# A change to a kernel

A Trainium2 kernel in raw Bass. Each change is traced through the code before it is run; then its result is given, and at the end why.

## The inputs

The reference program's inputs, by name, type and shape:

~~~text
x: float32 [8, 128, 512]
itok_B_0_23: int32 [8]
L0_cond_W: float32 [512, 512]
L0_cond_b: float32 [512]
L0_cond_lora_As: float32 [32, 512, 16]
L0_cond_lora_Bs: float32 [32, 16, 512]
L0_ffn_base_w: float32 [512, 512]
L0_ffn_base_b: float32 [512]
L0_ffn_A: float32 [64, 512]
L0_ffn_B: float32 [16, 512, 64]
L0_ffn_router_w: float32 [16, 512]
~~~

## The kernel

This version passes the check below. Parts that the changes do not touch are left out, as marked.

~~~python
from contextlib import ExitStack
import concourse.bass as bass
from concourse import mybir
F32 = mybir.dt.float32
F32R = mybir.dt.float32r
I32 = mybir.dt.int32
ALU = mybir.AluOpType
ACT = mybir.ActivationFunctionType
AX_X = mybir.AxisListType.X
P = 128
NT = 8
D = 512
KC = D // P
R = 16
RH = 64
E = 16
SMALL = RH + E
W2N = D + SMALL
MVN = R + W2N
MVA = MVN + R
W2H = W2N // 2
MVH = MVN // 2
BANK = 512
GN = E * RH
GC = GN // P
GH = GC // 2
SLOTS = 32
AL = 2 * KC * R
LORA_SCALE = 2.0
DELTA_SCALE = 0.5
TOPW_EPS = 1e-6
HR = 4 * R
HT = HR + 2
NB = 3
FOLDS = (1, 0, 2, 3)
W_LEFT, W_RIGHT = slice(0, D // 2), slice(D // 2, D)
W2_LEFT, W2_RIGHT = slice(D, D + W2H), slice(D + W2H, D + W2N)
WARM_UP = 17
ACT_TABLES = 2
def adaln_ffn_kernel(nc, x_t, x_n, w_cat, tables, slots, b1, b2, experts, out):
    with ExitStack() as ctx:
        def sb(name, shape, dt=F32):
            return ctx.enter_context(nc.sbuf_tensor(name, shape, dt))
        def bank(name, shape=(P, D)):
            return ctx.enter_context(nc.psum_tensor(name, list(shape), F32))
        def sem(name):
            return ctx.enter_context(nc.semaphore(name))
        xt_raw = sb("xt_raw", [P, NT, KC * P])
        xn = sb("xn", [P, NT, D])
        w_raw_all = sb("w_raw_all", [P, KC * (D + W2N)])
# ... lines 51 to 74 left out
        e_lo = sb("e_lo", [P, GC, D], F32R)
        x_hi = sb("x_hi", [P, 2, KC, P], F32R)
        x_lo = sb("x_lo", [P, 2, KC, P], F32R)
        ident = sb("ident", [P, P])
        ones = sb("ones", [P, P], F32R)
        zeros = e_hi[:, 0, 0:2 * P]
        h_stack = sb("h_stack", [P, HT])
        ht = sb("ht", [HT, 2, P], F32R)
        h_first = sb("h_first", [P, P])
        ht_first_hi = sb("ht_first_hi", [P, P], F32R)
        ht_first_lo = sb("ht_first_lo", [P, P], F32R)
        routed = sb("routed", [P, 2, SMALL])
        neg_max = sb("neg_max", [P, 1])
        probs = sb("probs", [P, E + 8])
        prob_sum = sb("prob_sum", [P, 1])
        top8 = sb("top8", [P, 8])
        den0 = sb("den0", [P, 1])
        den = sb("den", [P, 1])
        rden = sb("rden", [P, 1])
        weight_rows = w_raw_all[:, 0:NB * GC * P].rearrange("p (a j n) -> p a j n", a=NB, j=GC)
        hidden = w_raw_all[:, NB * GC * P:NB * (GC + 1) * P].rearrange("p (a n) -> p a n", a=NB)
        weight_cols = w_raw_all[RH:SMALL, NB * (GC + 1) * P:NB * (GC + 2) * P].rearrange(
            "p (a n) -> p a n", a=NB)
        g = exp_raw_all[:, 0:GC * P].rearrange("p (j n) -> p j n", j=GC)
        gt_hi = w_hi_all[:, 0:2 * GC * P].rearrange("p (a j n) -> p a j n", a=2, j=GC)
        gt_lo = w_lo_all[:, 0:2 * GC * P].rearrange("p (a j n) -> p a j n", a=2, j=GC)
        spill = nc.dram_tensor("spill", (NT, 2, GC, P), F32, kind="Internal").ap()
        pairs = [bank(f"pair{n}", (P, 2 * BANK)) for n in range(4)]
        ps_c = pairs[1]
        ps_b = pairs[2]
        ps_z = pairs[0:2]
        ps_d = [pairs[2][:, 0:BANK], pairs[2][:, BANK:]]
        ps_warm = pairs[3][:, BANK:BANK + 2 * P]
        ps_ht = pairs[3][0:HT, 0:P]
        ps_ht_first = pairs[3][:, 0:P]
        ps_rt = pairs[3][0:SMALL, P:2 * P]
        rest = pairs[3][:, BANK:BANK + E + 8]
        picked = pairs[3][:, BANK + 2 * E:BANK + 3 * E]
        ps_last = [ps_d[1][:, 0:D // 2], pairs[0][:, 0:D // 2]]
        def w2_cols(ps):
            return ps[:, BANK - W2H:BANK + W2H]
        a_cols = (slice(0, R), slice(MVN, MVA))
        z_lora = (BANK - MVH, BANK + MVH - R)
        z_small = (BANK - MVH + R, BANK - MVH)
        z_base = (z_small[0] + SMALL, z_small[1] + SMALL)
# ... lines 120 to 157 left out
        el_pool_done = sem("el_pool_done")
        el_done = sem("el_done")
        warm = sem("warm")
        pe_warm = sem("pe_warm")
        consts = sem("consts")
        low_row_set = sem("low_row_set")
        xh_done = sem("xh_done")
        lah_done = sem("lah_done")
        xl_early = sem("xl_early")
        x_done = sem("x_done")
        pe_first = sem("pe_first")
        pe_x = sem("pe_x")
        hh_done = sem("hh_done")
        hl_done = sem("hl_done")
        pe_ht = sem("pe_ht")
        ht_done = sem("ht_done")
        ht_first_done = sem("ht_first_done")
        pe_z = sem("pe_z")
        small_done = sem("small_done")
        max_done = sem("max_done")
        exp_done = sem("exp_done")
        top_done = sem("top_done")
        top_cut = sem("top_cut")
        rest_done = sem("rest_done")
        picked_done = sem("picked_done")
        den0_done = sem("den0_done")
        den_done = sem("den_done")
        rden_done = sem("rden_done")
        weights_done = sem("weights_done")
        pe_rt = sem("pe_rt")
        wc_done = sem("wc_done")
        rt_done = sem("rt_done")
        acc_done = sem("acc_done")
        g_done = sem("g_done")
        gh_done = sem("gh_done")
        gl_done = sem("gl_done")
# ... lines 194 to 197 left out
        def _(sp):
            def load_w(k):
                sp.dma_start(w_raw[:, k, :], w_cat[k]).then_inc(in_w[k], 16)
# ... lines 201 to 208 left out
            for t in range(NT - ACT_TABLES):
                slot = sp.value_load(slot_row[0:1, t:t + 1], min_val=0, max_val=SLOTS - 1)
                src = tables[bass.ds(slot, 1), :, :].rearrange("o p n -> p (o n)")
                sp.dma_start(lora_raw[:, t, :], src).then_inc(in_lora, 16)
            def load_experts(q):
                js = slice(q * GC // 4, (q + 1) * GC // 4)
                sp.dma_start(exp_raw[:, js, :], experts[:, js, :]).then_inc(in_exp[q], 16)
            def load_residual(q):
                ts = slice(2 * q, 2 * q + 2)
                sp.dma_start(xn[:, ts, :], x_n[:, ts, :]).then_inc(in_xn[q], 16)
# ... lines 219 to 226 left out
            def stack_rows(t):
                for part, done, row in ((c_hi, ch_done, 0), (c_lo, cl_done, 2 * R)):
                    sp.wait_ge(done, 1)
                    sp.dma_start(c_stack[row:row + 2 * R, t, :].bitcast(F32),
                                 part[R * t:R * t + R, :].unsqueeze(1).to_broadcast([R, 2, W2N]).bitcast(F32)
                                 ).then_inc(stacked[t], 16)
# ... lines 233 to 240 left out
            def spread_routing(t):
                b = t % NB
                sp.wait_ge(wc_done, t + 1)
                sp.dma_start(spill[t].rearrange("a j n -> (a j) n"), weight_cols[:, b, :]).then_inc(spilled[b], 16)
                sp.wait_ge(rt_done, t + 1)
                sp.dma_start(hidden[RH:P, b, :], hidden[0:RH, b, :]).then_inc(doubled[b], 16)
                sp.wait_ge(spilled[b], 16 * (t // NB + 1))
                if t >= NB:
                    sp.wait_ge(g_done, 2 * (t - NB) + 2)
                for a in range(2):
                    sp.dma_start(weight_rows[a * RH:(a + 1) * RH, b, :, :],
                                 spill[t, a].partition_broadcast(RH)).then_inc(spread[b], 16)
            def store(t):
                sp.wait_ge(out_done, t + 1)
                sp.dma_start(out[t], xn[:, t, :]).then_inc(stored, 16)
# ... lines 256 to 275 left out
        def _(pool):
            pool.memset(ident[:, :], 0.0).then_inc(consts, 1)
            pool.wait_ge(consts, 1)
            pool.affine_select(out=ident[:, :], in_=ident[:, :], compare_op=ALU.not_equal, fill=1.0,
                               base=0, pattern=[[-1, P]], channel_multiplier=1).then_inc(consts, 1)
            pool.memset(ones[:, :].bitcast(F32), 1.0).then_inc(consts, 1)
            pool.memset(probs[:, E:E + 8], -1.0).then_inc(consts, 1)
            pool.memset(h_stack[:, HR:HT], 1.0).then_inc(consts, 1)
            pool.memset(h_first[:, :], 0.0).then_inc(consts, 1)
            def x_lo_part(t):
                par = t % 2
                pool.wait_ge(xh_done, t + 1)
                pool.tensor_tensor(x_lo[:, par].rearrange("p k n -> p (k n)"), xt_raw[:, t, :],
                                   x_hi[:, par].rearrange("p k n -> p (k n)").bitcast(F32),
                                   ALU.subtract).then_inc(x_done, 1)
            def lora_a_parts(t):
                cols = a_cols[t % 2]
                la = lora_raw[:, t, 0:KC * R].rearrange("p (k r) -> p k r", k=KC)
                pool.wait_ge(in_lora, 16 * NT)
                if t >= 2:
                    pool.wait_ge(pe_first, t - 1)
                pool.tensor_copy(p_hi[:, :, cols], la).then_inc(lah_done, 1)
                pool.wait_ge(lah_done, t + 1)
                pool.tensor_tensor(p_lo[:, :, cols], la, p_hi[:, :, cols].bitcast(F32),
                                   ALU.subtract).then_inc(x_done, 1)
            def split_experts_lo(q):
                js = slice(q * GC // 4, (q + 1) * GC // 4)
                pool.wait_ge(eh_done, q + 1)
                pool.tensor_tensor(e_lo[:, js, :], exp_raw[:, js, :], e_hi[:, js, :].bitcast(F32),
                                   ALU.subtract).then_inc(el_pool_done, 1)
            pool.wait_ge(ph_done, 1)
            lora_a_parts(0)
            lora_a_parts(1)
            x_lo_part(2)
            lora_a_parts(2)
            split_experts_lo(2)
            x_lo_part(3)
            lora_a_parts(3)
            split_experts_lo(3)
            for t in range(4, NT):
                x_lo_part(t)
                lora_a_parts(t)
        @block.scalar
        def _(act):
# ... lines 320 to 331 left out
            def x_hi_part(t):
                par = t % 2
                if t >= 2:
                    act.wait_ge(pe_x, t - 1)
                nc.scalar.activation(x_hi[:, par].rearrange("p k n -> p (k n)"), xt_raw[:, t, :],
                                     ACT.Copy).then_inc(xh_done, 1)
            def split_experts(q):
                js = slice(q * GC // 4, (q + 1) * GC // 4)
                act.wait_ge(in_exp[q], 16)
                nc.scalar.activation(e_hi[:, js, :], exp_raw[:, js, :], ACT.Copy).then_inc(eh_done, 1)
            def folded_hi(n):
                act.wait_ge(pe_p, n + 1)
                nc.scalar.activation(p_hi[:, FOLDS[n], R:MVN], w2_cols(pairs[FOLDS[n]]),
                                     ACT.Copy).then_inc(ph_done, 1)
            act.wait_ge(in_xt[0], 16)
            x_hi_part(0)
            x_hi_part(1)
            act.wait_ge(in_lora, 16 * NT)
            nc.scalar.activation(lb_hi[:, :, :].rearrange("p k (t r) -> p t k r", t=NT),
                                 lora_raw[:, :, KC * R:AL].rearrange("p t (k r) -> p t k r", k=KC),
                                 ACT.Copy).then_inc(lbh_done, 1)
            for n in range(KC):
                folded_hi(n)
# ... lines 355 to 357 left out
            act.wait_ge(bias_step, KC + 1)
            nc.scalar.activation(bp_hi[:, :], bias_part[:, :], ACT.Copy).then_inc(bph_done, 1)
            act.wait_ge(pe_c, 1)
            nc.scalar.activation(c_hi[:, :], w2_cols(ps_c), ACT.Copy).then_inc(ch_done, 1)
            def lora_first():
                z = z_lora[0]
                act.wait_ge(pe_first, 1)
                act.wait_ge(consts, 6)
                nc.scalar.activation(h_first[:, 0:R], ps_z[0][:, z:z + R], ACT.Copy,
                                     scale=LORA_SCALE).then_inc(hh_done, 1)
            def lora_first_t():
                act.wait_ge(pe_ht, 1)
                nc.scalar.activation(ht_first_hi[:, :], ps_ht_first, ACT.Copy).then_inc(ht_done, 1)
            h_parts = h_stack[:, 0:HR].rearrange("p (a r b) -> p a b r", a=2, b=2)
            def lora_hi(t):
                z = z_lora[t % 2]
                act.wait_ge(pe_first, t + 1)
                if t >= 2:
                    act.wait_ge(pe_ht, t)
                src = ps_z[t % 2][:, z:z + R].unsqueeze(1).to_broadcast([P, 2, R])
                nc.scalar.activation(h_parts[:, :, 0, :].bitcast(F32R), src, ACT.Copy, scale=LORA_SCALE).then_inc(hh_done, 1)
            def lora_t(t):
                act.wait_ge(pe_ht, t + 1)
                if t >= 3:
                    act.wait_ge(pe_z, t - 1)
                nc.scalar.activation(ht[:, t % 2, :], ps_ht, ACT.Copy).then_inc(ht_done, 1)
            def exps(t):
                act.wait_ge(small_done, t + 1)
                act.wait_ge(max_done, t + 1)
                if t >= 1:
                    act.wait_ge(picked_done, t)
                    act.wait_ge(den0_done, t)
                else:
                    act.wait_ge(consts, 6)
                nc.scalar.activation(probs[:, 0:E], routed[:, t % 2, RH:SMALL], ACT.Exp,
                                     bias=neg_max[:, 0:1],
                                     accum_out=prob_sum[:, 0:1]).then_inc(exp_done, 1)
            def routing_rows(t):
                b = t % NB
                act.wait_ge(pe_rt, t + 1)
                if t >= NB:
                    act.wait_ge(spilled[b], 16 * (t // NB))
                    act.wait_ge(g_done, 2 * (t - NB) + 2)
                nc.scalar.activation(weight_cols[:, b, :], ps_rt[RH:SMALL, :], ACT.Copy).then_inc(wc_done, 1)
                nc.scalar.activation(hidden[0:RH, b, :], ps_rt[0:RH, :], ACT.Copy).then_inc(rt_done, 1)
            def g_hi(t, half):
                js = slice(half * GH, (half + 1) * GH)
                act.wait_ge(g_done, 2 * t + half + 1)
                if t >= 2:
                    act.wait_ge(pe_d, t - 1)
                nc.scalar.activation(gt_hi[:, t % 2, js, :], g[:, js, :], ACT.Copy).then_inc(gh_done, 1)
            lora_first()
            split_experts(2)
            lora_first_t()
            act.wait_ge(pe_bias, 1)
            nc.scalar.activation(bias_hi[HR:HT, :], w2_cols(ps_b)[HR:HT, :], ACT.Copy).then_inc(bh_done, 1)
            act.wait_ge(in_xt[1], 16)
            x_hi_part(2)
            lora_hi(1)
            exps(0)
            lora_t(1)
            x_hi_part(3)
            split_experts(3)
            lora_hi(2)
            routing_rows(0)
            exps(1)
            lora_t(2)
            act.wait_ge(in_xt[2], 16)
            x_hi_part(4)
            lora_hi(3)
            routing_rows(1)
            exps(2)
            lora_t(3)
            g_hi(0, 0)
            g_hi(0, 1)
            lora_hi(4)
            routing_rows(2)
            exps(3)
            for t in range(NT - 1):
                if t + 5 < NT:
                    x_hi_part(t + 5)
                if t + 4 < NT:
                    lora_t(t + 4)
                g_hi(t + 1, 0)
                g_hi(t + 1, 1)
                if t + NB < NT:
                    routing_rows(t + NB)
                if t + 4 < NT:
                    exps(t + 4)
                if t + 5 < NT:
                    lora_hi(t + 5)
        @block.vector
        def _(dve):
            nc.vector.memset(zeros.bitcast(F32), 0.0).then_inc(warm, 1)
            nc.vector.memset(low_row[HR:HT, :], -1.0).then_inc(low_row_set, 1)
            dve.wait_ge(low_row_set, 1)
            nc.vector.memset(low_row[HR:HR + 1, :], 0.0).then_inc(low_row_set, 1)
            dve.wait_ge(in_w2_first, 16)
            nc.vector.tensor_copy(w_hi[:, 0, W2_LEFT], w_raw[:, 0, W2_LEFT]).then_inc(wh_first, 1)
            nc.vector.tensor_copy(w_hi[:, 0, W2_RIGHT], w_raw[:, 0, W2_RIGHT]).then_inc(wh_first, 1)
            dve.wait_ge(wh_first, 2)
            nc.vector.tensor_tensor(w_lo[:, 0, D:], w_raw[:, 0, D:], w_hi[:, 0, D:].bitcast(F32),
                                    ALU.subtract).then_inc(wl_first, 1)
            dve.wait_ge(wh_left, 1)
            dve.wait_ge(wh_done, 1)
            nc.vector.tensor_tensor(w_lo[:, 0, 0:D], w_raw[:, 0, 0:D], w_hi[:, 0, 0:D].bitcast(F32),
                                    ALU.subtract).then_inc(wl_done, 1)
            for k in range(1, KC):
                dve.wait_ge(in_w[k], 16)
                nc.vector.tensor_copy(w_hi[:, k, D:], w_raw[:, k, D:]).then_inc(wh_first, 1)
                dve.wait_ge(wh_first, k + 2)
                nc.vector.tensor_tensor(w_lo[:, k, D:], w_raw[:, k, D:], w_hi[:, k, D:].bitcast(F32),
                                        ALU.subtract).then_inc(wl_first, 1)
                dve.wait_ge(wh_done, k + 1)
                nc.vector.tensor_tensor(w_lo[:, k, 0:D], w_raw[:, k, 0:D], w_hi[:, k, 0:D].bitcast(F32),
                                        ALU.subtract).then_inc(wl_done, 1)
            def x_lo_early(t):
                dve.wait_ge(xh_done, t + 1)
                nc.vector.tensor_tensor(x_lo[:, t].rearrange("p k n -> p (k n)"), xt_raw[:, t, :],
                                        x_hi[:, t].rearrange("p k n -> p (k n)").bitcast(F32),
                                        ALU.subtract).then_inc(xl_early, 1)
            def bias_part_of(k):
                if k == 0:
                    dve.wait_ge(in_b, 32)
                    nc.vector.tensor_scalar(bias_part[:, :], w_raw[:, 0, D:], b1_col[:, 0:1], None,
                                            ALU.mult).then_inc(bias_step, 1)
                    dve.wait_ge(bias_step, 1)
                    nc.vector.tensor_tensor(bias_part[0:1, SMALL:], bias_part[0:1, SMALL:], b2_row[0:1, :],
# ... lines 486 to 491 left out
            def folded_lo(n):
                dve.wait_ge(ph_done, n + 1)
                m = FOLDS[n]
                nc.vector.tensor_tensor(p_lo[:, m, R:MVN], w2_cols(pairs[m]),
                                        p_hi[:, m, R:MVN].bitcast(F32), ALU.subtract).then_inc(pl_done, 1)
            def split_experts_lo(q):
                js = slice(q * GC // 4, (q + 1) * GC // 4)
                dve.wait_ge(eh_done, q + 1)
                nc.vector.tensor_tensor(e_lo[:, js, :], exp_raw[:, js, :], e_hi[:, js, :].bitcast(F32),
                                        ALU.subtract).then_inc(el_done, 1)
            x_lo_early(0)
            x_lo_early(1)
            dve.wait_ge(lbh_done, 1)
            nc.vector.tensor_tensor(lb_lo[:, :, :].rearrange("p k (t r) -> p t k r", t=NT),
                                    lora_raw[:, :, KC * R:AL].rearrange("p t (k r) -> p t k r", k=KC),
                                    lb_hi[:, :, :].rearrange("p k (t r) -> p t k r", t=NT).bitcast(F32),
                                    ALU.subtract).then_inc(lbl_done, 1)
            bias_part_of(0)
            bias_part_of(1)
# ... lines 511 to 517 left out
            nc.vector.tensor_tensor(bp_lo[:, :], bias_part[:, :], bp_hi[:, :].bitcast(F32),
                                    ALU.subtract).then_inc(bpl_done, 1)
            dve.wait_ge(ch_done, 1)
            nc.vector.tensor_tensor(c_lo[:, :], w2_cols(ps_c), c_hi[:, :].bitcast(F32),
                                    ALU.subtract).then_inc(cl_done, 1)
            def lora_first_lo():
                dve.wait_ge(ht_done, 1)
                nc.vector.tensor_tensor(ht_first_lo[:, :], ps_ht_first, ht_first_hi[:, :].bitcast(F32),
                                        ALU.subtract).then_inc(ht_first_done, 1)
            def stack_bias():
                dve.wait_ge(bh_done, 1)
                dve.wait_ge(low_row_set, 2)
                nc.vector.scalar_tensor_tensor(out=c_stack[HR:HT, 1, :], in0=bias_hi[HR:HT, :].bitcast(F32),
                                               scalar=low_row[HR:HT, 0:1], in1=w2_cols(ps_b)[HR:HT, :],
                                               op0=ALU.mult, op1=ALU.add).then_inc(bias_rows, 1)
            h_parts = h_stack[:, 0:HR].rearrange("p (a r b) -> p a b r", a=2, b=2)
            def lora_lo(t):
                z = z_lora[t % 2]
                dve.wait_ge(hh_done, t + 1)
                nc.vector.scalar_tensor_tensor(
                    out=h_parts[:, :, 1, :].bitcast(F32R),
                    in0=ps_z[t % 2][:, z:z + R].unsqueeze(1).to_broadcast([P, 2, R]),
                    scalar=LORA_SCALE, in1=h_parts[:, :, 0, :],
                    op0=ALU.mult, op1=ALU.subtract).then_inc(hl_done, 1)
            def read_z(t):
                par = t % 2
                dve.wait_ge(pe_z, t + 1)
                if t >= 2:
                    dve.wait_ge(pe_rt, t - 1)
                if t >= 1:
                    dve.wait_ge(exp_done, t)
                nc.vector.tensor_copy(routed[:, par, :],
                                      ps_z[par][:, z_small[par]:z_base[par]]).then_inc(small_done, 1)
                dve.wait_ge(small_done, t + 1)
                nc.vector.tensor_reduce(neg_max[:, :], routed[:, par, RH:SMALL], AX_X, ALU.max,
                                        negate=True).then_inc(max_done, 1)
                dve.wait_ge(in_xn[t // 2], 16)
                nc.vector.tensor_tensor(xn[:, t, :], ps_z[par][:, z_base[par]:z_base[par] + D], xn[:, t, :],
                                        ALU.add).then_inc(acc_done, 1)
            def route(t):
                dve.wait_ge(consts, 6)
                dve.wait_ge(exp_done, t + 1)
                nc.vector.max(top8[:, :], probs[:, :]).then_inc(top_done, 1)
                dve.wait_ge(top_done, t + 1)
                nc.vector.memset(top8[:, 2:8], -1.0).then_inc(top_cut, 1)
                nc.vector.tensor_scalar(den0[:, :], prob_sum[:, :], TOPW_EPS, top8[:, 0:1],
                                        ALU.mult, ALU.add).then_inc(den0_done, 1)
                dve.wait_ge(top_cut, t + 1)
                nc.vector.match_replace(rest, top8[:, :], probs[:, :], 0.0).then_inc(rest_done, 1)
                dve.wait_ge(den0_done, t + 1)
                nc.vector.tensor_scalar(den[:, :], den0[:, :], top8[:, 1:2], -1.0 / DELTA_SCALE,
                                        ALU.add, ALU.mult).then_inc(den_done, 1)
                dve.wait_ge(rest_done, t + 1)
                nc.vector.tensor_tensor(picked, rest[:, 0:E], probs[:, 0:E],
                                        ALU.subtract).then_inc(picked_done, 1)
                dve.wait_ge(den_done, t + 1)
                nc.vector.reciprocal(rden[:, :], den[:, :]).then_inc(rden_done, 1)
                dve.wait_ge(picked_done, t + 1)
                dve.wait_ge(rden_done, t + 1)
                nc.vector.tensor_scalar(routed[:, t % 2, RH:SMALL].rearrange("p (a j) -> p j a", a=2),
                                        picked.rearrange("p (j a) -> p j a", a=2), rden[:, 0:1],
                                        None, ALU.mult).then_inc(weights_done, 1)
            def weigh(t, half):
                b = t % NB
                js = slice(half * GH, (half + 1) * GH)
                if half == 0:
                    dve.wait_ge(doubled[b], 16 * (t // NB + 1))
                    dve.wait_ge(spread[b], 32 * (t // NB + 1))
                    if t == 0:
                        dve.wait_ge(el_done, 2)
                        dve.wait_ge(el_pool_done, 2)
                if t >= 1:
                    dve.wait_ge(gh_done, 2 * (t - 1) + half + 1)
                    dve.wait_ge(gl_done, 2 * (t - 1) + half + 1)
                nc.vector.tensor_tensor(g[:, js, :], weight_rows[:, b, js, :],
                                        hidden[:, b, :].unsqueeze(1).to_broadcast([P, GH, P]),
                                        ALU.mult).then_inc(g_done, 1)
            def g_lo(t, half):
                js = slice(half * GH, (half + 1) * GH)
                dve.wait_ge(gh_done, 2 * t + half + 1)
                nc.vector.tensor_tensor(gt_lo[:, t % 2, js, :], g[:, js, :],
                                        gt_hi[:, t % 2, js, :].bitcast(F32),
                                        ALU.subtract).then_inc(gl_done, 1)
            def finish(t):
                dve.wait_ge(pe_d, t + 1)
                dve.wait_ge(acc_done, t + 1)
                nc.vector.tensor_tensor(xn[:, t, :], ps_d[t % 2], xn[:, t, :], ALU.add).then_inc(out_done, 1)
# ... lines 605 to 644 left out
        def _(pe):
            def mm(out_ap, lhs, rhs, first, last):
                return nc.tensor.matmul(out_ap, lhs, rhs, start=first, stop=last)
            def halves(pair, lo_col, border, lhs, rhs, first, last):
                mm(pair[:, lo_col:BANK], lhs, rhs[:, 0:border], first, last)
                n = rhs.shape[-1] - border
                return mm(pair[:, BANK:BANK + n], lhs, rhs[:, border:], first, last)
# ... lines 652 to 655 left out
            def fold_pass(m, k, lhs, rhs, first, last):
                return halves(pairs[m], BANK - W2H, W2H, lhs[:, k, m * P:(m + 1) * P],
                              rhs[:, k, D:], first, last)
            def fold_first(m, out_cols, cols):
                mm(pairs[m][:, out_cols], w_hi[:, 0, m * P:(m + 1) * P], w_hi[:, 0, cols], True, False)
# ... lines 661 to 687 left out
            def fold_last(m):
                fold_pass(m, KC - 1, w_hi, w_hi, False, False)
                fold_pass(m, KC - 1, w_hi, w_lo, False, False)
                fold_pass(m, KC - 1, w_lo, w_hi, False, True).then_inc(pe_p, 1)
# ... lines 692 to 705 left out
            def x_first(t):
                if t < 2:
                    pe.wait_ge(xl_early, t + 1)
                    pe.wait_ge(x_done, t + 1)
                else:
                    pe.wait_ge(x_done, 2 * t)
                if t >= 2:
                    pe.wait_ge(acc_done, t - 1)
                elif t == 1:
                    pe.wait_ge(cl_done, 1)
                out_cols, cols = first_half[t % 2]
                x_side(t, out_cols, cols).then_inc(pe_first, 1)
            def x_other(t):
                out_cols, cols = other_half[t % 2]
                x_side(t, out_cols, cols).then_inc(pe_x, 1)
            def x_side(t, out_cols, cols):
                par = t % 2
                for k in range(KC):
                    if t == 0 and k == 0:
                        pe.wait_ge(pl_done, KC)
                    for n, (lhs, rhs) in enumerate(((x_hi, p_hi), (x_hi, p_lo), (x_lo, p_hi))):
                        last = mm(ps_z[par][:, out_cols], lhs[:, par, k, :], rhs[:, k, cols],
                                  k == 0 and n == 0, k == KC - 1 and n == 2)
                return last
            def bias():
                pe.wait_ge(consts, 6)
                pe.wait_ge(bph_done, 1)
                pe.wait_ge(bpl_done, 1)
                halves(ps_b, BANK - W2H, W2H, ones[:, :], bp_hi[:, :], True, False)
                halves(ps_b, BANK - W2H, W2H, ones[:, :], bp_lo[:, :], False, True).then_inc(pe_bias, 1)
            def lora_first_transpose():
                pe.wait_ge(hh_done, 1)
                pe.wait_ge(consts, 6)
                nc.tensor.transpose(ps_ht_first, h_first[:, :], ident[:, :]).then_inc(pe_ht, 1)
            def lora_first_product():
                border = BANK - z_small[0]
                def part(lhs, rhs, last):
                    nc.tensor.matmul(ps_z[0][:, z_small[0]:BANK], lhs, rhs[:, 0:border],
                                     start=False, stop=last, skip_group_check=True)
                    return nc.tensor.matmul(ps_z[0][:, BANK:BANK + W2N - border], lhs, rhs[:, border:],
                                            start=False, stop=last, skip_group_check=True)
                pe.wait_ge(ht_done, 1)
                pe.wait_ge(ch_done, 1)
                part(ht_first_hi[:, :], c_hi, False)
                pe.wait_ge(cl_done, 1)
                part(ht_first_hi[:, :], c_lo, False)
                pe.wait_ge(ht_first_done, 1)
                part(ht_first_lo[:, :], c_hi, False)
                pe.wait_ge(bias_rows, 1)
                part(ones[HR:HT, :], c_stack[HR:HT, 1, :], True).then_inc(pe_z, 1)
            def lora_transpose(t):
                pe.wait_ge(hh_done, t + 1)
                pe.wait_ge(hl_done, t)
                pe.wait_ge(ht_done, t)
                if t == 1:
                    pe.wait_ge(ht_first_done, 1)
                if t >= 2:
                    pe.wait_ge(rt_done, t - 1)
                nc.tensor.transpose(ps_ht, h_stack[:, :], ident[:, :]).then_inc(pe_ht, 1)
            def lora_product(t):
                par = t % 2
                pe.wait_ge(ht_done, t + 1)
                pe.wait_ge(stacked[t], 32)
                if t == 1:
                    pe.wait_ge(bias_rows, 1)
                else:
                    pe.wait_ge(stacked_bias, 16)
                border = BANK - z_small[par]
                nc.tensor.matmul(ps_z[par][:, z_small[par]:BANK], ht[:, par, :], c_stack[:, t, 0:border],
                                 start=False, stop=True, skip_group_check=True)
                nc.tensor.matmul(ps_z[par][:, BANK:BANK + W2N - border], ht[:, par, :], c_stack[:, t, border:],
                                 start=False, stop=True, skip_group_check=True).then_inc(pe_z, 1)
            def routing_transpose(t):
                pe.wait_ge(weights_done, t + 1)
                if t >= 1:
                    pe.wait_ge(rt_done, t)
                pe.wait_ge(ht_done, min(t + 2, NT))
                nc.tensor.transpose(ps_rt, routed[:, t % 2, :], ident[:, :]).then_inc(pe_rt, 1)
            def experts_product(t, chunks, out_ap, cols):
                par = t % 2
                for c in chunks:
                    if c in (0, GH):
                        pe.wait_ge(gh_done, 2 * t + (1 if c == 0 else 2))
                        pe.wait_ge(gl_done, 2 * t + (1 if c == 0 else 2))
                    for n, (lhs, rhs) in enumerate(((gt_hi, e_hi), (gt_hi, e_lo), (gt_lo, e_hi))):
                        last = mm(out_ap, lhs[:, par, c, :], rhs[:, c, cols],
                                  c == 0 and n == 0, c == GC - 1 and n == 2)
                if chunks[-1] == GC - 1:
                    last.then_inc(pe_d, 1)
            def iteration(t):
                def experts_part(*chunks):
                    experts_product(t, chunks, ps_d[t % 2], slice(0, D))
                if t + 4 < NT:
                    x_other(t + 4)
                if t >= 2:
                    pe.wait_ge(out_done, t - 1)
                experts_part(0)
                if t + 4 < NT:
                    lora_transpose(t + 4)
                experts_part(1, 2, 3)
                if t + NB < NT:
                    routing_transpose(t + NB)
                experts_part(4, 5)
                if t + 4 < NT:
                    lora_product(t + 4)
                experts_part(6)
                if t + 5 < NT:
                    x_first(t + 5)
                experts_part(7)
            x_first(0)
            x_other(0)
            lora_first_transpose()
            bias()
            x_first(1)
            lora_first_product()
            x_other(1)
            lora_transpose(1)
            x_first(2)
            routing_transpose(0)
            lora_product(1)
            x_other(2)
            lora_transpose(2)
            x_first(3)
            lora_product(2)
            routing_transpose(1)
            x_other(3)
            lora_transpose(3)
            x_first(4)
            lora_product(3)
            routing_transpose(2)
            pe.wait_ge(eh_done, 4)
            pe.wait_ge(el_done, 2)
            pe.wait_ge(el_pool_done, 2)
            for t in range(NT - 1):
                iteration(t)
            pe.wait_ge(acc_done, NT - 1)
# ... lines 842 to 844 left out
def kernel(x, itok_B_0_23, L0_cond_W, L0_cond_b, L0_cond_lora_As, L0_cond_lora_Bs, L0_ffn_base_w,
# ... lines 846 to 867 left out
    aps = [nc.dram_tensor(n, v.shape, mybir.dt.from_np(v.dtype), kind="ExternalInput").ap()
           for n, v in arrays.items()]
    out = nc.dram_tensor("out", (NT, P, D), F32, kind="ExternalOutput").ap()
# ... lines 871 to 874 left out
~~~

## The check

Each version is built for the chip and then run in the instruction-level simulator with its race detector on. The run must end, and the outputs must be finite and agree with the reference within bounds. A version can fail by a data race, a semaphore race, a deadlock, NaN or inf, wrong values, a read of memory that it has not written, or a refusal by the build. The simulator fills memory that was never written with NaN and refuses most reads of bytes that still belong to an earlier tile.

## Change 1, to the kernel above

~~~diff
--- before.py
+++ after.py
@@ -31,6 +31,7 @@
 TOPW_EPS = 1e-6
 HR = 4 * R
 HT = HR + 2
+T_H, T_W, TN = RH, RH + 2 * R, RH + 2 * R + E
 NB = 3
 FOLDS = (1, 0, 2, 3)
 W_LEFT, W_RIGHT = slice(0, D // 2), slice(D // 2, D)
@@ -78,12 +79,11 @@
         ident = sb("ident", [P, P])
         ones = sb("ones", [P, P], F32R)
         zeros = e_hi[:, 0, 0:2 * P]
-        h_stack = sb("h_stack", [P, HT])
         ht = sb("ht", [HT, 2, P], F32R)
         h_first = sb("h_first", [P, P])
         ht_first_hi = sb("ht_first_hi", [P, P], F32R)
         ht_first_lo = sb("ht_first_lo", [P, P], F32R)
-        routed = sb("routed", [P, 2, SMALL])
+        turned = sb("turned", [P, 2, TN])
         neg_max = sb("neg_max", [P, 1])
         probs = sb("probs", [P, E + 8])
         prob_sum = sb("prob_sum", [P, 1])
@@ -93,7 +93,7 @@
         rden = sb("rden", [P, 1])
         weight_rows = w_raw_all[:, 0:NB * GC * P].rearrange("p (a j n) -> p a j n", a=NB, j=GC)
         hidden = w_raw_all[:, NB * GC * P:NB * (GC + 1) * P].rearrange("p (a n) -> p a n", a=NB)
-        weight_cols = w_raw_all[RH:SMALL, NB * (GC + 1) * P:NB * (GC + 2) * P].rearrange(
+        weight_cols = w_raw_all[T_W:TN, NB * (GC + 1) * P:NB * (GC + 2) * P].rearrange(
             "p (a n) -> p a n", a=NB)
         g = exp_raw_all[:, 0:GC * P].rearrange("p (j n) -> p j n", j=GC)
         gt_hi = w_hi_all[:, 0:2 * GC * P].rearrange("p (a j n) -> p a j n", a=2, j=GC)
@@ -105,9 +105,9 @@
         ps_z = pairs[0:2]
         ps_d = [pairs[2][:, 0:BANK], pairs[2][:, BANK:]]
         ps_warm = pairs[3][:, BANK:BANK + 2 * P]
-        ps_ht = pairs[3][0:HT, 0:P]
+        ps_ht = pairs[3][0:2 * R, 0:P]
         ps_ht_first = pairs[3][:, 0:P]
-        ps_rt = pairs[3][0:SMALL, P:2 * P]
+        ps_turned = pairs[3][0:TN, P:2 * P]
         rest = pairs[3][:, BANK:BANK + E + 8]
         picked = pairs[3][:, BANK + 2 * E:BANK + 3 * E]
         ps_last = [ps_d[1][:, 0:D // 2], pairs[0][:, 0:D // 2]]
@@ -161,6 +161,7 @@
         pe_warm = sem("pe_warm")
         consts = sem("consts")
         low_row_set = sem("low_row_set")
+        ht_ones = sem("ht_ones")
         xh_done = sem("xh_done")
         lah_done = sem("lah_done")
         xl_early = sem("xl_early")
@@ -171,9 +172,11 @@
         hl_done = sem("hl_done")
         pe_ht = sem("pe_ht")
         ht_done = sem("ht_done")
+        ht_again_done = sem("ht_again_done")
         ht_first_done = sem("ht_first_done")
         pe_z = sem("pe_z")
         small_done = sem("small_done")
+        res_done = sem("res_done")
         max_done = sem("max_done")
         exp_done = sem("exp_done")
         top_done = sem("top_done")
@@ -184,7 +187,7 @@
         den_done = sem("den_done")
         rden_done = sem("rden_done")
         weights_done = sem("weights_done")
-        pe_rt = sem("pe_rt")
+        pe_turned = sem("pe_turned")
         wc_done = sem("wc_done")
         rt_done = sem("rt_done")
         acc_done = sem("acc_done")
@@ -280,7 +283,6 @@
                                base=0, pattern=[[-1, P]], channel_multiplier=1).then_inc(consts, 1)
             pool.memset(ones[:, :].bitcast(F32), 1.0).then_inc(consts, 1)
             pool.memset(probs[:, E:E + 8], -1.0).then_inc(consts, 1)
-            pool.memset(h_stack[:, HR:HT], 1.0).then_inc(consts, 1)
             pool.memset(h_first[:, :], 0.0).then_inc(consts, 1)
             def x_lo_part(t):
                 par = t % 2
@@ -362,25 +364,27 @@
             def lora_first():
                 z = z_lora[0]
                 act.wait_ge(pe_first, 1)
-                act.wait_ge(consts, 6)
+                act.wait_ge(consts, 5)
                 nc.scalar.activation(h_first[:, 0:R], ps_z[0][:, z:z + R], ACT.Copy,
                                      scale=LORA_SCALE).then_inc(hh_done, 1)
             def lora_first_t():
                 act.wait_ge(pe_ht, 1)
                 nc.scalar.activation(ht_first_hi[:, :], ps_ht_first, ACT.Copy).then_inc(ht_done, 1)
-            h_parts = h_stack[:, 0:HR].rearrange("p (a r b) -> p a b r", a=2, b=2)
             def lora_hi(t):
                 z = z_lora[t % 2]
                 act.wait_ge(pe_first, t + 1)
-                if t >= 2:
-                    act.wait_ge(pe_ht, t)
-                src = ps_z[t % 2][:, z:z + R].unsqueeze(1).to_broadcast([P, 2, R])
-                nc.scalar.activation(h_parts[:, :, 0, :].bitcast(F32R), src, ACT.Copy, scale=LORA_SCALE).then_inc(hh_done, 1)
-            def lora_t(t):
-                act.wait_ge(pe_ht, t + 1)
+                if t == 3:
+                    act.wait_ge(pe_ht, 2)
+                elif t >= 4:
+                    act.wait_ge(pe_turned, t - 3)
+                h_parts = turned[:, t % 2, T_H:T_W].rearrange("p (r b) -> p b r", b=2)
+                nc.scalar.activation(h_parts[:, 0, :].bitcast(F32R), ps_z[t % 2][:, z:z + R], ACT.Copy,
+                                     scale=LORA_SCALE).then_inc(hh_done, 1)
+            def lora_t(t, src):
                 if t >= 3:
                     act.wait_ge(pe_z, t - 1)
-                nc.scalar.activation(ht[:, t % 2, :], ps_ht, ACT.Copy).then_inc(ht_done, 1)
+                nc.scalar.activation(ht[0:2 * R, t % 2, :], src, ACT.Copy).then_inc(ht_done, 1)
+                nc.scalar.activation(ht[2 * R:HR, t % 2, :], src, ACT.Copy).then_inc(ht_again_done, 1)
             def exps(t):
                 act.wait_ge(small_done, t + 1)
                 act.wait_ge(max_done, t + 1)
@@ -388,18 +392,20 @@
                     act.wait_ge(picked_done, t)
                     act.wait_ge(den0_done, t)
                 else:
-                    act.wait_ge(consts, 6)
-                nc.scalar.activation(probs[:, 0:E], routed[:, t % 2, RH:SMALL], ACT.Exp,
+                    act.wait_ge(consts, 5)
+                nc.scalar.activation(probs[:, 0:E], turned[:, t % 2, T_W:TN], ACT.Exp,
                                      bias=neg_max[:, 0:1],
                                      accum_out=prob_sum[:, 0:1]).then_inc(exp_done, 1)
-            def routing_rows(t):
+            def turned_rows(t):
                 b = t % NB
-                act.wait_ge(pe_rt, t + 1)
+                act.wait_ge(pe_turned, t + 1)
+                if t + 2 < NT:
+                    lora_t(t + 2, ps_turned[T_H:T_W, :])
                 if t >= NB:
                     act.wait_ge(spilled[b], 16 * (t // NB))
                     act.wait_ge(g_done, 2 * (t - NB) + 2)
-                nc.scalar.activation(weight_cols[:, b, :], ps_rt[RH:SMALL, :], ACT.Copy).then_inc(wc_done, 1)
-                nc.scalar.activation(hidden[0:RH, b, :], ps_rt[0:RH, :], ACT.Copy).then_inc(rt_done, 1)
+                nc.scalar.activation(weight_cols[:, b, :], ps_turned[T_W:TN, :], ACT.Copy).then_inc(wc_done, 1)
+                nc.scalar.activation(hidden[0:RH, b, :], ps_turned[0:RH, :], ACT.Copy).then_inc(rt_done, 1)
             def g_hi(t, half):
                 js = slice(half * GH, (half + 1) * GH)
                 act.wait_ge(g_done, 2 * t + half + 1)
@@ -415,33 +421,29 @@
             x_hi_part(2)
             lora_hi(1)
             exps(0)
-            lora_t(1)
+            act.wait_ge(pe_ht, 2)
+            lora_t(1, ps_ht)
             x_hi_part(3)
             split_experts(3)
             lora_hi(2)
-            routing_rows(0)
             exps(1)
-            lora_t(2)
+            turned_rows(0)
             act.wait_ge(in_xt[2], 16)
             x_hi_part(4)
             lora_hi(3)
-            routing_rows(1)
             exps(2)
-            lora_t(3)
+            turned_rows(1)
             g_hi(0, 0)
             g_hi(0, 1)
             lora_hi(4)
-            routing_rows(2)
             exps(3)
             for t in range(NT - 1):
                 if t + 5 < NT:
                     x_hi_part(t + 5)
-                if t + 4 < NT:
-                    lora_t(t + 4)
+                if t + 2 < NT:
+                    turned_rows(t + 2)
                 g_hi(t + 1, 0)
                 g_hi(t + 1, 1)
-                if t + NB < NT:
-                    routing_rows(t + NB)
                 if t + 4 < NT:
                     exps(t + 4)
                 if t + 5 < NT:
@@ -449,6 +451,7 @@
         @block.vector
         def _(dve):
             nc.vector.memset(zeros.bitcast(F32), 0.0).then_inc(warm, 1)
+            nc.vector.memset(ht[HR:HT, :, :].bitcast(F32), 1.0).then_inc(ht_ones, 1)
             nc.vector.memset(low_row[HR:HT, :], -1.0).then_inc(low_row_set, 1)
             dve.wait_ge(low_row_set, 1)
             nc.vector.memset(low_row[HR:HR + 1, :], 0.0).then_inc(low_row_set, 1)
@@ -530,32 +533,32 @@
                 nc.vector.scalar_tensor_tensor(out=c_stack[HR:HT, 1, :], in0=bias_hi[HR:HT, :].bitcast(F32),
                                                scalar=low_row[HR:HT, 0:1], in1=w2_cols(ps_b)[HR:HT, :],
                                                op0=ALU.mult, op1=ALU.add).then_inc(bias_rows, 1)
-            h_parts = h_stack[:, 0:HR].rearrange("p (a r b) -> p a b r", a=2, b=2)
             def lora_lo(t):
                 z = z_lora[t % 2]
+                h_parts = turned[:, t % 2, T_H:T_W].rearrange("p (r b) -> p b r", b=2)
                 dve.wait_ge(hh_done, t + 1)
-                nc.vector.scalar_tensor_tensor(
-                    out=h_parts[:, :, 1, :].bitcast(F32R),
-                    in0=ps_z[t % 2][:, z:z + R].unsqueeze(1).to_broadcast([P, 2, R]),
-                    scalar=LORA_SCALE, in1=h_parts[:, :, 0, :],
-                    op0=ALU.mult, op1=ALU.subtract).then_inc(hl_done, 1)
+                nc.vector.scalar_tensor_tensor(out=h_parts[:, 1, :].bitcast(F32R), in0=ps_z[t % 2][:, z:z + R],
+                                               scalar=LORA_SCALE, in1=h_parts[:, 0, :],
+                                               op0=ALU.mult, op1=ALU.subtract).then_inc(hl_done, 1)
             def read_z(t):
                 par = t % 2
                 dve.wait_ge(pe_z, t + 1)
                 if t >= 2:
-                    dve.wait_ge(pe_rt, t - 1)
+                    dve.wait_ge(pe_turned, t - 1)
                 if t >= 1:
                     dve.wait_ge(exp_done, t)
-                nc.vector.tensor_copy(routed[:, par, :],
-                                      ps_z[par][:, z_small[par]:z_base[par]]).then_inc(small_done, 1)
+                nc.vector.tensor_copy(turned[:, par, T_W:TN],
+                                      ps_z[par][:, z_small[par] + RH:z_base[par]]).then_inc(small_done, 1)
                 dve.wait_ge(small_done, t + 1)
-                nc.vector.tensor_reduce(neg_max[:, :], routed[:, par, RH:SMALL], AX_X, ALU.max,
+                nc.vector.tensor_reduce(neg_max[:, :], turned[:, par, T_W:TN], AX_X, ALU.max,
                                         negate=True).then_inc(max_done, 1)
+                nc.vector.tensor_copy(turned[:, par, 0:RH],
+                                      ps_z[par][:, z_small[par]:z_small[par] + RH]).then_inc(res_done, 1)
                 dve.wait_ge(in_xn[t // 2], 16)
                 nc.vector.tensor_tensor(xn[:, t, :], ps_z[par][:, z_base[par]:z_base[par] + D], xn[:, t, :],
                                         ALU.add).then_inc(acc_done, 1)
             def route(t):
-                dve.wait_ge(consts, 6)
+                dve.wait_ge(consts, 5)
                 dve.wait_ge(exp_done, t + 1)
                 nc.vector.max(top8[:, :], probs[:, :]).then_inc(top_done, 1)
                 dve.wait_ge(top_done, t + 1)
@@ -574,7 +577,7 @@
                 nc.vector.reciprocal(rden[:, :], den[:, :]).then_inc(rden_done, 1)
                 dve.wait_ge(picked_done, t + 1)
                 dve.wait_ge(rden_done, t + 1)
-                nc.vector.tensor_scalar(routed[:, t % 2, RH:SMALL].rearrange("p (a j) -> p j a", a=2),
+                nc.vector.tensor_scalar(turned[:, t % 2, T_W:TN].rearrange("p (a j) -> p j a", a=2),
                                         picked.rearrange("p (j a) -> p j a", a=2), rden[:, 0:1],
                                         None, ALU.mult).then_inc(weights_done, 1)
             def weigh(t, half):
@@ -728,14 +731,14 @@
                                   k == 0 and n == 0, k == KC - 1 and n == 2)
                 return last
             def bias():
-                pe.wait_ge(consts, 6)
+                pe.wait_ge(consts, 5)
                 pe.wait_ge(bph_done, 1)
                 pe.wait_ge(bpl_done, 1)
                 halves(ps_b, BANK - W2H, W2H, ones[:, :], bp_hi[:, :], True, False)
                 halves(ps_b, BANK - W2H, W2H, ones[:, :], bp_lo[:, :], False, True).then_inc(pe_bias, 1)
             def lora_first_transpose():
                 pe.wait_ge(hh_done, 1)
-                pe.wait_ge(consts, 6)
+                pe.wait_ge(consts, 5)
                 nc.tensor.transpose(ps_ht_first, h_first[:, :], ident[:, :]).then_inc(pe_ht, 1)
             def lora_first_product():
                 border = BANK - z_small[0]
@@ -753,18 +756,17 @@
                 part(ht_first_lo[:, :], c_hi, False)
                 pe.wait_ge(bias_rows, 1)
                 part(ones[HR:HT, :], c_stack[HR:HT, 1, :], True).then_inc(pe_z, 1)
-            def lora_transpose(t):
-                pe.wait_ge(hh_done, t + 1)
-                pe.wait_ge(hl_done, t)
-                pe.wait_ge(ht_done, t)
-                if t == 1:
-                    pe.wait_ge(ht_first_done, 1)
-                if t >= 2:
-                    pe.wait_ge(rt_done, t - 1)
-                nc.tensor.transpose(ps_ht, h_stack[:, :], ident[:, :]).then_inc(pe_ht, 1)
+            def lora_transpose():
+                pe.wait_ge(hh_done, 2)
+                pe.wait_ge(hl_done, 1)
+                pe.wait_ge(ht_done, 1)
+                pe.wait_ge(ht_first_done, 1)
+                nc.tensor.transpose(ps_ht, turned[:, 1, T_H:T_W], ident[:, :]).then_inc(pe_ht, 1)
             def lora_product(t):
                 par = t % 2
                 pe.wait_ge(ht_done, t + 1)
+                pe.wait_ge(ht_again_done, t)
+                pe.wait_ge(ht_ones, 1)
                 pe.wait_ge(stacked[t], 32)
                 if t == 1:
                     pe.wait_ge(bias_rows, 1)
@@ -775,12 +777,18 @@
                                  start=False, stop=True, skip_group_check=True)
                 nc.tensor.matmul(ps_z[par][:, BANK:BANK + W2N - border], ht[:, par, :], c_stack[:, t, border:],
                                  start=False, stop=True, skip_group_check=True).then_inc(pe_z, 1)
-            def routing_transpose(t):
+            def turn(t):
                 pe.wait_ge(weights_done, t + 1)
+                pe.wait_ge(res_done, t + 1)
+                if t + 2 < NT:
+                    pe.wait_ge(hh_done, t + 3)
+                    pe.wait_ge(hl_done, t + 2)
                 if t >= 1:
                     pe.wait_ge(rt_done, t)
-                pe.wait_ge(ht_done, min(t + 2, NT))
-                nc.tensor.transpose(ps_rt, routed[:, t % 2, :], ident[:, :]).then_inc(pe_rt, 1)
+                else:
+                    pe.wait_ge(ht_done, 2)
+                    pe.wait_ge(ht_again_done, 1)
+                nc.tensor.transpose(ps_turned, turned[:, t % 2, :], ident[:, :]).then_inc(pe_turned, 1)
             def experts_product(t, chunks, out_ap, cols):
                 par = t % 2
                 for c in chunks:
@@ -800,12 +808,9 @@
                 if t >= 2:
                     pe.wait_ge(out_done, t - 1)
                 experts_part(0)
-                if t + 4 < NT:
-                    lora_transpose(t + 4)
-                experts_part(1, 2, 3)
-                if t + NB < NT:
-                    routing_transpose(t + NB)
-                experts_part(4, 5)
+                if t + 2 < NT:
+                    turn(t + 2)
+                experts_part(1, 2, 3, 4, 5)
                 if t + 4 < NT:
                     lora_product(t + 4)
                 experts_part(6)
@@ -819,20 +824,17 @@
             x_first(1)
             lora_first_product()
             x_other(1)
-            lora_transpose(1)
+            lora_transpose()
             x_first(2)
-            routing_transpose(0)
             lora_product(1)
             x_other(2)
-            lora_transpose(2)
+            turn(0)
             x_first(3)
             lora_product(2)
-            routing_transpose(1)
             x_other(3)
-            lora_transpose(3)
+            turn(1)
             x_first(4)
             lora_product(3)
-            routing_transpose(2)
             pe.wait_ge(eh_done, 4)
             pe.wait_ge(el_done, 2)
             pe.wait_ge(el_pool_done, 2)
~~~

### Trace

1. Diff inventory, in order.
- Constants: T_H=64, T_W=96, TN=112.
- SBUF: `h_stack` and `routed` go; `turned` [P,2,112] is added; `weight_cols` moves to partitions 96:112.
- PSUM: `ps_ht` shrinks to 32 rows; `ps_turned` (112 rows, columns 128:256 of `pairs[3]`) replaces `ps_rt`.
- Semaphores: `ht_ones`, `ht_again_done`, `res_done` are new; `pe_turned` replaces `pe_rt`.
- Pool: one memset goes; `consts` waits fall from 6 to 5.
- Scalar: `lora_hi`, `lora_t`, `exps`, `turned_rows` and the call order change.
- Vector: `ht` memset, `lora_lo`, split `read_z`, `route` output.
- Tensor: `lora_transpose` runs once, `turn(t)` is added, `lora_product` gains waits, the order changes.

2. `consts`. Remaining increments: ident memset, affine_select, ones, probs tail, h_first: five. The printed waits outside Pool all ask for 5, so each one still covers the last memset. No printed line still waits for 6.

3. Layout of `turned`. Does the new stack give the same `ht` rows? Formerly "p (a r b)" gave row 32a+2r+b. Now columns 64:96 hold 2r+b, and two copies land in `ht[0:2 * R]` and `ht[2 * R:HR]`, rows 0:32 and 32:64. That is the same order. Rows 64:66 were transposed ones; now `memset(ht[HR:HT, :, :].bitcast(F32), 1.0)` writes both slots, and `pe.wait_ge(ht_ones, 1)` precedes the first product. Every one of the 66 rows has a writer.

4. Operand legality. The scalar reads of PSUM start at partitions 64 (32 rows), 96 (16 rows) and 0 (64 rows); writes start at 0, 32, 96 and 0. All are quadrant starts, and the 32-row forms stay inside a quadrant. The transposes are [128,32] to [32,128] and [128,112] to [112,128], with a 128-square identity. `weight_cols` columns 3456:3840 fit in 4416. Vector `lora_lo` has one PSUM tensor, `in0`, and an SBUF `in1`, consistent with the single PSUM input rule.

5. Which tile's h rides with `turn(t)`? It reads slot t%2, and tile t+2 has that parity. `hh_done`: lora_first gives 1 and lora_hi(n) gives n+1, so `wait_ge(hh_done, t + 3)` means lora_hi(t+2). `hl_done`: lora_lo(n) gives n, so t+2 is right. t=0 asks 3 and 2; t=3 asks 6 and 5; t=5 asks 8 and 7. t=6 and 7 skip the waits and transpose h left from tiles 6 and 7: written bytes, unused outputs, no later writer.

6. Can lora_hi overwrite h before it is read? lora_hi(1) and lora_hi(2) are the first writes to slots 1 and 0. lora_hi(3) waits `pe_ht` 2, the lone `lora_transpose`. lora_hi(4) waits `pe_turned` 1, i.e. turn(0), the reader of h(2). lora_hi(7) waits 4, i.e. turn(3), the reader of h(5). The vector half follows through `hh_done`.

7. Residual and weight columns. read_z(t) writes 96:112 and 0:64 after `pe_turned >= t-1`, that is turn(t-2). `exp_done >= t` frees `neg_max`. PSUM source widths are 16 (`z_small+64` to `z_base`) and 64. neg_max reads 96:112 after `small_done`. The in-place route write follows `exp_done >= t+1`, and exps itself waited on `max_done`. turn waits `weights_done` and `res_done` at t+1, so the residual and weight columns are complete.

8. `ht` slots. lora_t(1) raises `ht_done` to 2 and `ht_again_done` to 1; product(t) waits t+1 and t, both exact. lora_t(3) rewrites slot 1 after `pe_z >= 2`, product(1); lora_t(7) after 6, product(5). lora_t(2) is slot 0's first write to rows 0:64.

9. Bank 0 of `pairs[3]`. `ps_ht_first` readers: `ht_done` 1 and `ht_first_done` 1 are awaited before `lora_transpose`. `ps_ht` readers: turn(0) waits `ht_done` 2 and `ht_again_done` 1. turn(t≥1) waits `rt_done >= t`, raised by the last scalar read in turned_rows(t-1). Are the earlier lora_t and weight reads covered? The Trainium skill's "PSUM — Partial Sum Buffer" states that the ScalarE queue is strict FIFO, and the final read sits behind them. Vector `rest` and `picked` lie in the other bank.

10. `ps_z` bank. The old per-tile transpose waited for the h reads before lora_product. Those waits now live in turn(t-2), ahead of product(t) on the tensor queue: turn(0) before product(2), turn(1) before product(3), turn(2) before product(4) inside iteration(0). Closed by the same counts as step 5.

11. Prologue deadlock? Product(1) needs lora_t(1), fed by `lora_transpose`. read_z(1) then allows exps(1), and turned_rows(0) follows. turn(0) needs route(0) and h(2), both available without exps(1). x_first(3) comes after turn(0); lora_hi(3) comes after turned_rows(0). Product(2) uses lora_t(2); read_z(2) serves exps(2). turn(1) needs h(3) and route(1), neither needing turned_rows(1). Product(3) then gets lora_t(3), and read_z(3) feeds exps(3). x_first(4) feeds lora_hi(4). No printed cycle.

12. Loop. Iteration(0): experts_part(0) needs g_hi(0,0), already issued. turn(2) needs lora_hi(4), route(2) and rt_done 2 from turned_rows(1). turned_rows(2), with its lora_t(4), comes before g_hi(1); it has no `spilled` or `g_done` waits, and lora_t(4) waits `pe_z` 3, product(2), already ahead on the tensor queue, so product(4) can proceed. Iteration(3): turn(5), then lora_t(7) waits pe_z 6, then product(7), which matches. Iteration(5): turn(7) waits rt_done 7 from turned_rows(6); turned_rows(7) waits g_done 10, weigh(4), and feeds g_hi(7) in the scalar pass t=6. Iteration(6) has no turn.

13. The vector call order and the SP call order are among the left-out lines. Compared with the old tensor queue, turn(t+2) asks for lora_lo(t+4) exactly where `lora_transpose(t+4)` did, and for route(t+2) later than before. Rows for tile t+2 appear in scalar pass t, still a pass ahead of g_hi(t+2). A hang could come from weigh(0) queued before read_z(1), or a similar early weigh; nothing printed shows it.

14. Buffer reuse for hidden rows. `turned_rows(t)` at t=3 waits `spilled[0]` 16 and `g_done` 2, so the store and weigh(0) are finished; weigh waited on `doubled`, which finished that DMA's read too. Moving `weight_cols` to 96:112 leaves all sixteen rows inside the same raw weight area, and `spread_routing` reads it under that name after `wc_done`.

15. Weighing: no certain fault was found. The riskiest access is the shared `turned` slot, where h of tile t+2 lies beside routing of tile t; `wait_ge(hh_done, t + 3)`, `wait_ge(hl_done, t + 2)` and lora_hi's `wait_ge(pe_turned, t - 3)` close it. The residual risk is a hang through unseen vector or SP order. The forecast is a pass.

Verdict before the run: it passes the check (chance of passing: 83 in 100).

### Result

The version passed the check. It also gave the right result on a Trainium2 chip.

## Why change 1 passed

A near version failed with a data race:

~~~text
RaceCondition: Serialization hazard (Pool instruction with Q7 core 4 writing SBUF partitions 64-79 then Pool instruction with Q7 core 0 writing SBUF partitions 64-79): the earlier instruction is Pool instruction #9 and engine Pool is only synchronized with Pool instructions through #5 when the current instruction issues; two Q7 cores both reading, or both writing, the same 16 SBUF partitions at the same time can corrupt data and hang the Pool engine (seen on trn2 hardware). Make the Pool engine wait for the earlier instruction's completion before it issues the current one.
Earlier instruction:
[cut]
~~~

From that version to this one (the hunks that bear on the fault; 5 others are left out):

~~~diff
--- before.py
+++ after.py
@@ -162,4 +162,5 @@
         consts = sem("consts")
         low_row_set = sem("low_row_set")
+        ht_ones = sem("ht_ones")
         xh_done = sem("xh_done")
         lah_done = sem("lah_done")
@@ -283,5 +284,4 @@
             pool.memset(ones[:, :].bitcast(F32), 1.0).then_inc(consts, 1)
             pool.memset(probs[:, E:E + 8], -1.0).then_inc(consts, 1)
-            pool.memset(ht[HR:HT, :, :].bitcast(F32), 1.0).then_inc(consts, 1)
             pool.memset(h_first[:, :], 0.0).then_inc(consts, 1)
             def x_lo_part(t):
@@ -452,4 +452,5 @@
         def _(dve):
             nc.vector.memset(zeros.bitcast(F32), 0.0).then_inc(warm, 1)
+            nc.vector.memset(ht[HR:HT, :, :].bitcast(F32), 1.0).then_inc(ht_ones, 1)
             nc.vector.memset(low_row[HR:HT, :], -1.0).then_inc(low_row_set, 1)
             dve.wait_ge(low_row_set, 1)
@@ -766,4 +767,5 @@
                 pe.wait_ge(ht_done, t + 1)
                 pe.wait_ge(ht_again_done, t)
+                pe.wait_ge(ht_ones, 1)
                 pe.wait_ge(stacked[t], 32)
                 if t == 1:
~~~

The easiest place to break is the constant fill of `ht`, which the change moves away from partition 0. The new line is `nc.vector.memset(ht[HR:HT, :, :].bitcast(F32), 1.0).then_inc(ht_ones, 1)`, with `HR` = 64 and `HT` = 66. In the near version the same fill was a Pool memset, placed between `pool.memset(probs[:, E:E + 8], -1.0)` and `pool.memset(h_first[:, :], 0.0)`.

Pool cores are counted from the operand's start partition. Core 0 therefore writes partitions 64-79 for an operand starting at 64, while core 4 writes them for a 128-partition operand starting at 0. The message reports this pair, with Pool synchronized only through #5 and the earlier instruction #9 still open. Instruction #9 is likely the `probs` memset and the current one likely the `ht` fill.

The deciding rule comes from the message. On Vector the fill uses no Q7 core, and `pe.wait_ge(ht_ones, 1)` orders it before `lora_product` reads it. The Pool operands left in the printed block all start at partition 0, so each group of 16 partitions keeps its core. The old `pool.memset(h_stack[:, HR:HT], 1.0)` was safe for that reason: 64 and 66 were columns there. The near version on a chip: not run.

The trace in hindsight. The forecast was right, but its stated main risk, the shared `turned` slot, is not what the near version failed on. Step 3 decided the case in part: it found the Vector writer of rows 64:66 and its wait, `ht_ones`. No step asked what a Pool operand starting at partition 64 would do, so the engine choice was never tested as a risk. The counts in steps 5, 6, 8 and 9 recompute correctly and close the h, `ht` and bank reuse. Steps 11 to 13 rested partly on the left-out Vector and SP call order; the result settles their doubt about a hang, in the simulator and on the chip.

To carry over. When a Pool fill changes from a column slice over all partitions to a slice starting at a nonzero partition, recount the Q7 cores from that start against neighbouring Pool instructions with no completion wait between them. If the fill goes to another engine instead, check that its first reader waits on the new semaphore.
